# A change to a kernel

A Trainium2 kernel in Tile for eight cores. Each change is traced through the code before it is run; then its result is given, and at the end why.

## The inputs

From the reference program:

~~~python
kernel_name = 'mk_decoder_preln_d1_seqx_r4_b51232'
~~~

The reference program's inputs, by name, type and shape, before any split over the cores:

~~~text
x: bfloat16 [4, 512, 512]
fside_BxS2xS2_0: bfloat16 [4, 512, 512]
ctx_1024: bfloat16 [4, 512, 256]
L0_attn_w_qa: bfloat16 [512, 384]
L0_attn_q_norm_w: bfloat16 [384]
L0_attn_w_qb: bfloat16 [384, 3072]
L0_attn_w_kva: bfloat16 [512, 192]
L0_attn_kv_norm_w: bfloat16 [128]
L0_attn_w_kvb: bfloat16 [128, 4096]
L0_attn_w_o: bfloat16 [2048, 512]
L0_ffn_router_w: bfloat16 [8, 512]
L0_ffn_w1: bfloat16 [8, 512, 128]
L0_ffn_w2: bfloat16 [8, 128, 512]
L0_ffn_w3: bfloat16 [8, 512, 128]
~~~

## The kernel

This version passes the check below.

~~~python
import math
from contextlib import ExitStack
import numpy as np
from concourse import bass, mybir
from concourse.libnrt import PhysicalAddress
from concourse.replica_groups import get_dma_mask_from_physical, logical_to_physical_core_id
from concourse.mybir import AluOpType as ALU, ActivationFunctionType as AF, AxisListType as AX
BF = mybir.dt.bfloat16
F32 = mybir.dt.float32
I32 = mybir.dt.int32
def input_shard_spec():
    return {
        "x": (("core_a", "core_b"), None, None),
        "fside_BxS2xS2_0": (("core_a", "core_b"), None, None),
        "ctx_1024": (("core_a", "core_b"), None, None),
    }
def _tables():
    dr = 64
    pos2 = np.arange(0, dr, 2, dtype=np.float32)
    inv = (1.0 / 10000.0 ** (pos2 / dr)).astype(np.float32)
    wl = 2.0 * np.pi / inv
    ramp = np.clip((2048 / wl - 1.0) / 3.0, 0.0, 1.0)
    inv = inv * (1.0 - ramp) + inv / 16.0 * ramp
    fr = np.outer(np.arange(512, dtype=np.float32), inv)
    emb = np.concatenate([fr, fr], axis=-1)
    f = 0.1 * math.log(16.0) + 1.0
    return (np.cos(emb) * f).astype(np.float32), (np.sin(emb) * f).astype(np.float32)
def kernel(tc, ins, outs):
    import ml_dtypes
    nc = tc.nc
    V, S, T, G, SY = nc.vector, nc.scalar, nc.tensor, nc.gpsimd, nc.sync
    bf = ml_dtypes.bfloat16
    SCALE = 1.0 / math.sqrt(192.0)
    MAGIC = float(1.5 * 2 ** 23)
    SAFE = 1e15
    TINY = float(2.0 ** -62)
    x, fs, ctx = ins["x"], ins["fside_BxS2xS2_0"], ins["ctx_1024"]
    out = outs[0]
    OFF = (0, 256, 448, 576)
    cos, sin = _tables()
    qt = np.zeros((2, 128, 2, 256), np.float32)
    kt = np.zeros((128, 2, 512), np.float32)
    mk = np.zeros((2, 128, 64), np.float32)
    am = np.zeros((2, 128, 2, 512), np.float32)
    for hh in range(2):
        kt[hh * 64:hh * 64 + 64, 0] = cos.T
        kt[hh * 64:hh * 64 + 64, 1] = sin.T
    for p in range(2):
        own = 2 * np.arange(256) + p
        for hh in range(2):
            qt[p, hh * 64:hh * 64 + 64, 0] = cos[own].T
            qt[p, hh * 64:hh * 64 + 64, 1] = sin[own].T
        mk[p] = (np.arange(128)[:, None] <= own[None, :64])
        for s in range(2):
            am[p, :, s] = np.where(np.arange(512)[None, :] <= own[s * 128:(s + 1) * 128, None], 0.0, -1e30)
    qt_d = nc.inline_tensor(qt, "qtab")
    kt_d = nc.inline_tensor(kt, "ktab")
    mk_d = nc.inline_tensor(mk.astype(bf), "masktab")
    am_d = nc.inline_tensor(am.astype(bf), "addmask")
    id_d = nc.inline_tensor(np.eye(128, dtype=np.float32).astype(bf), "identbf")
    idf_d = nc.inline_tensor(np.eye(128, dtype=np.float32), "identf")
    rot = np.zeros((128, 128), np.float32)
    for m in range(128):
        if m % 64 < 32:
            rot[m + 32, m] = -1
        else:
            rot[m - 32, m] = 1
    rot_d = nc.inline_tensor(rot.astype(bf), "rottab")
    pid = nc.partition_id()
    par = pid % 2
    b2 = (pid // 2) * 2
    es = ExitStack()
    with es:
        wp = es.enter_context(tc.tile_pool(name="w", bufs=1))
        sb = es.enter_context(tc.tile_pool(name="sb", bufs=1))
        ps = es.enter_context(tc.tile_pool(name="ps", bufs=4, space=bass.MemoryType.PSUM))
        ea = ExitStack()
        wk = ea.enter_context(tc.tile_pool(name="wk", bufs=2))
        sa = ea.enter_context(tc.tile_pool(name="sa", bufs=1))
        def pt(name="pt"):
            return ps.tile([128, 512], F32, tag="a", name=name)
        def ptb(name="ptb"):
            return ps.tile([128, 1024], BF, tag="a", name=name)
        def pt2(name="pt2"):
            return ps.tile([128, 1024], F32, tag="s", bufs=2, name=name)
        xt = [sa.tile([128, 512], BF, name=f"xt{j}") for j in range(4)]
        for j in range(4):
            SY.dma_start(out=xt[j][:], in_=x[0, j * 128:(j + 1) * 128])
        wkva = sa.tile([128, 4, 192], BF, name="wkva")
        SY.dma_start(out=wkva[:], in_=ins["L0_attn_w_kva"].rearrange("(p k) d -> p k d", p=128))
        ident = wp.tile([128, 128], BF, name="ident")
        S.dma_start(out=ident[:], in_=id_d[:, :])
        wqa = sa.tile([128, 4, 384], BF, name="wqa")
        SY.dma_start(out=wqa[:], in_=ins["L0_attn_w_qa"].rearrange("(p k) d -> p k d", p=128))
        qnw = wp.tile([128, 3], BF, name="qnw")
        G.dma_start(out=qnw[:], in_=ins["L0_attn_q_norm_w"].rearrange("(k p) -> p k", p=128))
        kvw = wp.tile([128, 1], BF, name="kvw")
        G.dma_start(out=kvw[:], in_=ins["L0_attn_kv_norm_w"].rearrange("(p k) -> p k", p=128))
        wqbv = ins["L0_attn_w_qb"].rearrange("(k p) d -> p k d", p=128)
        wq = [sa.tile([128, 3, 768], BF, name=f"wq{g}") for g in range(4)]
        ktab = sa.tile([128, 2, 512], F32, name="ktab_s")
        SY.dma_start(out=ktab[:], in_=kt_d[:, :, :])
        SY.dma_start(out=wq[0][:], in_=wqbv[:, :, 0:768])
        wkvb = wp.tile([128, 16, 256], BF, name="wkvb")
        SY.dma_start(out=wkvb[:], in_=ins["L0_attn_w_kvb"].rearrange("p (h d) -> p h d", h=16))
        identf = wp.tile([128, 128], F32, name="identf_s")
        SY.dma_start(out=identf[:], in_=idf_d[:, :])
        rotm = sa.tile([128, 128], BF, name="rotm")
        SY.dma_start(out=rotm[:], in_=rot_d[:, :])
        qtab = sa.tile([128, 2, 256], F32, name="qtab_s")
        SY.dma_start(out=qtab[:], in_=qt_d[bass.ds(par, 1)])
        mask = sa.tile([128, 64], BF, name="mask_s")
        SY.dma_start(out=mask[:], in_=mk_d[bass.ds(par, 1)])
        for g in range(1, 4):
            SY.dma_start(out=wq[g][:], in_=wqbv[:, :, g * 768:(g + 1) * 768])
        fsn = wp.tile([128, 4, 512], BF, name="fsn")
        SY.dma_start(out=fsn[:], in_=fs[0].rearrange("(k p) d -> p k d", p=128))
        dwn = wp.tile([128, 4, 256], BF, name="dwn")
        SY.dma_start(out=dwn[:], in_=ctx[0].rearrange("(k p) d -> p k d", p=128))
        wo = wp.tile([128, 16, 512], BF, name="wo")
        for g in range(2):
            SY.dma_start(out=wo[:, g * 8:g * 8 + 8], in_=ins["L0_attn_w_o"].rearrange("(h p) d -> p h d", p=128)[:, g * 8:g * 8 + 8])
        xg = x[0].rearrange("(i g) d -> g i d", g=2)
        xo = wp.tile([128, 2, 512], BF, name="xo")
        SY.dma_start(out=xo[:], in_=xg[bass.ds(par, 1)].rearrange("g (s p) d -> p (g s) d", p=128))
        rw = wp.tile([8, 512], BF, name="rw")
        SY.dma_start(out=rw[:], in_=ins["L0_ffn_router_w"][:, :])
        w1 = wp.tile([128, 8, 4, 128], BF, name="w1")
        w3 = wp.tile([128, 8, 4, 128], BF, name="w3")
        w2 = wp.tile([128, 8, 512], BF, name="w2")
        for e in (0, 4):
            SY.dma_start(out=w1[:, e:e + 4], in_=ins["L0_ffn_w1"][e:e + 4].rearrange("e (p k) f -> p e (k f)", p=128))
            SY.dma_start(out=w3[:, e:e + 4], in_=ins["L0_ffn_w3"][e:e + 4].rearrange("e (p k) f -> p e (k f)", p=128))
        SY.dma_start(out=w2[:], in_=ins["L0_ffn_w2"].rearrange("e f d -> f e d"))
        junk = wp.tile([128, 512], BF, name="junk")
        V.memset(junk[:], 0.0)
        ones = wp.tile([128, 128], BF, name="ones")
        V.memset(ones[:], 1.0)
        onesf = wp.tile([128, 128], F32, name="onesf")
        G.memset(onesf[:], 1.0)
        epsln = wp.tile([128, 1], F32, name="epsln")
        V.memset(epsln[:], 1e-5)
        epsr = wp.tile([128, 1], F32, name="epsr")
        V.memset(epsr[:], 1e-11)
        tiny = wp.tile([128, 1], F32, name="tiny")
        V.memset(tiny[:], TINY)
        magic = wp.tile([128, 1], F32, name="magic")
        V.memset(magic[:], MAGIC)
        LNEXP, SILU = "natural_log_exp_and_others", "silu_and_others"
        S.preload_act_table_set(LNEXP)
        def table(name, ins):
            with tc.issue_after(ins):
                return S.preload_act_table_set(name)
        qnwf = wp.tile([128, 3], F32, name="qnwf")
        G.tensor_copy(qnwf[:], qnw[:])
        kvwf = wp.tile([128, 1], F32, name="kvwf")
        G.tensor_copy(kvwf[:], kvw[:])
        def rsqrt(o, i, scale, eps, pool):
            t = pool.tile(list(i.shape), F32, tag={512: "f"}.get(i.shape[-1], f"rs{i.shape[-1]}"), bufs={512: 5, 256: 1}.get(i.shape[-1], 2), name="rs")
            S.activation(out=t[:], in_=i, func=AF.Ln, bias=eps[:, 0:1], scale=scale)
            S.activation(out=o, in_=t[:], func=AF.Exp, scale=-0.5)
        def layernorm(o, i, pool):
            st = pool.tile([128, 6], F32, name="st")
            V.bn_stats(st[:], i)
            mv = pool.tile([128, 2], F32, name="mv")
            V.bn_aggr(mv[:], st[:])
            r = pool.tile([128, 1], F32, name="rst")
            rsqrt(r[:], mv[:, 1:2], 1.0, epsln, pool)
            V.tensor_scalar(out=o, in0=i, scalar1=mv[:, 0:1], scalar2=r[:, 0:1], op0=ALU.subtract, op1=ALU.mult)
        def keep_warm(n, ins=None):
            p = pt2("warmup")
            with ExitStack() as st:
                if ins is not None:
                    st.enter_context(tc.issue_after(ins))
                for _ in range(n):
                    T.matmul(p[:, 0:512], ones[:], junk[:], start=True, stop=True, skip_group_check=True)
        keep_warm(8)
        wA = sa.tile([128, 4, 128], BF, name="wA")
        wB = sa.tile([128, 4, 128], BF, name="wB")
        for u in range(2):
            o = 64 * u
            G.tensor_copy(wA[:, :, o:o + 64], wkva[:, :, 128:192])
            G.tensor_scalar(out=wB[:, :, o:o + 32], in0=wkva[:, :, 160:192], scalar1=-1.0, scalar2=None, op0=ALU.mult)
            G.tensor_copy(wB[:, :, o + 32:o + 64], wkva[:, :, 128:160])
        xnT = sa.tile([128, 4, 512], BF, name="xnT")
        vcol = sa.tile([128, 4], F32, name="vcol")
        vcb = sa.tile([128, 4, 4], BF, name="vcb")
        for j in range(4):
            st = wk.tile([128, 6], F32, tag="st", name="st")
            V.bn_stats(st[:], xt[j][:])
            mv = wk.tile([128, 2], F32, name="mv1", bufs=4)
            V.bn_aggr(mv[:], st[:])
            nm = wk.tile([128, 1], F32, name="nm", bufs=4)
            xn = wk.tile([128, 512], BF, name="xn")
            if j % 2:
                V.tensor_scalar(out=xn[:], in0=xt[j][:], scalar1=mv[:, 0:1], scalar2=None, op0=ALU.subtract)
            else:
                V.tensor_scalar(out=nm[:], in0=mv[:, 0:1], scalar1=-1.0, scalar2=None, op0=ALU.mult)
                S.activation(out=xn[:], in_=xt[j][:], func=AF.Identity, bias=nm[:, 0:1])
            G.tensor_copy(vcol[:, j:j + 1], mv[:, 1:2])
            xv = xn[:].rearrange("t (p k) -> t k p", k=4)
            p = ptb()
            for k in range(4):
                last = T.transpose(p[:, k * 128:(k + 1) * 128], xv[:, k], ident[:])
            keep_warm(2, last.ins)
            dst, src = xnT[:, :, j * 128:(j + 1) * 128], p[:, 0:512].rearrange("p (k c) -> p k c", k=4)
            if j % 2:
                V.tensor_copy(dst, src)
            else:
                S.activation(out=dst, in_=src, func=AF.Copy)
        V.tensor_copy(vcb[:, 0], vcol[:])
        V.tensor_tensor(out=vcb[:, 1], in0=vcol[:], in1=vcb[:, 0], op=ALU.subtract)
        V.tensor_scalar(out=vcb[:, 2], in0=vcol[:], scalar1=384e-6, scalar2=None, op0=ALU.mult)
        V.tensor_scalar(out=vcb[:, 3], in0=vcol[:], scalar1=128e-6, scalar2=None, op0=ALU.mult)
        qan = sa.tile([128, 3, 256], BF, name="qan")
        xown = xnT[:].rearrange("p k (i g) -> p k g i", g=2)
        sq3 = wk.tile([128, 3, 256], BF, bufs=1, name="sq3")
        pqq = pt2("pqq")
        pq = [pqq[:, 0:256], pqq[:, 256:512], pqq[:, 512:768]]
        for r in range(3):
            for k in range(4):
                T.matmul(pq[r], wqa[:, k, r * 128:(r + 1) * 128], xown[:, k, bass.ds(par, 1), :], start=(k == 0), stop=(k == 3))
        S.activation(out=sq3[:, 0:2], in_=pqq[:, 0:512].rearrange("p (r q) -> p r q", r=2), func=AF.Square)
        S.activation(out=sq3[:, 2], in_=pqq[:, 512:768], func=AF.Square)
        pss = pt()
        for r in range(3):
            T.matmul(pss[:, 0:256], ones[:], sq3[:, r], start=(r == 0), stop=False, skip_group_check=True)
        idown = ident[:].rearrange("p (i g) -> p g i", g=2)
        for j in range(4):
            T.matmul(pss[:, j * 64:(j + 1) * 64], vcb[:, 2, j:j + 1].to_broadcast([128, 128]), idown[:, bass.ds(par, 1), :], start=False, stop=True, skip_group_check=True)
        rq = wk.tile([128, 256], F32, bufs=1, name="rq")
        rsqrt(rq[:], pss[:, 0:256], 1.0 / 384, epsr, wk)
        for r in range(3):
            V.scalar_tensor_tensor(out=qan[:, r], in0=pq[r], scalar=qnwf[:, r:r + 1], in1=rq[:], op0=ALU.mult, op1=ALU.mult)
        kvT = sa.tile([128, 512], BF, name="kvT")
        krz = [sa.tile([128, 512], BF, name=f"krz{u}") for u in range(2)]
        for u in range(2):
            G.memset(krz[u][:], 0.0)
        pk = pt()
        for k in range(4):
            T.matmul(pk[:], wkva[:, k, 0:128], xnT[:, k], start=(k == 0), stop=(k == 3))
        sq = wk.tile([128, 512], BF, bufs=1, name="sq")
        S.activation(out=sq[:], in_=pk[:], func=AF.Square)
        pss = pt()
        T.matmul(pss[:], ones[:], sq[:], start=True, stop=False, skip_group_check=True)
        for j in range(4):
            T.matmul(pss[:, j * 128:(j + 1) * 128], vcb[:, 3, j:j + 1].to_broadcast([128, 128]), ident[:], start=False, stop=True, skip_group_check=True)
        rk = wk.tile([128, 512], F32, tag="f", bufs=5, name="rk")
        rsqrt(rk[:], pss[:], 1.0 / 128, epsr, wk)
        V.scalar_tensor_tensor(out=kvT[:], in0=pk[:], scalar=kvwf[:, 0:1], in1=rk[:], op0=ALU.mult, op1=ALU.mult)
        pr = pt()
        for j in range(4):
            for i in range(2):
                T.matmul(pr[:, j * 128:(j + 1) * 128], vcb[:, i, j:j + 1].to_broadcast([128, 128]), ident[:], start=(i == 0), stop=(i == 1), skip_group_check=True)
        rr = wk.tile([128, 512], F32, tag="f", bufs=5, name="rr")
        rsqrt(rr[:], pr[:], 1.0, epsln, wk)
        pa, pb = pt(), pt()
        for k in range(4):
            T.matmul(pa[:], wA[:, k], xnT[:, k], start=(k == 0), stop=(k == 3))
        for k in range(4):
            T.matmul(pb[:], wB[:, k], xnT[:, k], start=(k == 0), stop=(k == 3))
        ta = wk.tile([128, 512], F32, tag="f", bufs=5, name="ta")
        tb = wk.tile([128, 512], F32, tag="f", bufs=5, name="tb")
        V.tensor_tensor(out=ta[:], in0=pa[:], in1=ktab[:, 0], op=ALU.mult)
        V.tensor_tensor(out=tb[:], in0=pb[:], in1=ktab[:, 1], op=ALU.mult)
        G.tensor_tensor(out=ta[:], in0=ta[:], in1=tb[:], op=ALU.add)
        for u in range(2):
            V.tensor_tensor(out=krz[u][64 * u:64 * u + 64], in0=ta[64 * u:64 * u + 64], in1=rr[64 * u:64 * u + 64], op=ALU.mult)
        wukT = [sa.tile([128, 8, 128], BF, name=f"wukT{g}") for g in range(2)]
        def wuk(g):
            p = ptb()
            for h in range(8):
                T.transpose(p[:, h * 128:(h + 1) * 128], wkvb[:, g * 8 + h, 0:128], ident[:])
            V.tensor_copy(wukT[g][:], p[:].rearrange("p (h c) -> p h c", h=8))
        qc = [sa.tile([128, 4, 256], BF, name=f"qc{g}") for g in range(4)]
        qr = [sa.tile([128, 2, 256], BF, name=f"qr{g}") for g in range(4)]
        P = [sa.tile([128, 2, 2, 640], BF, tag="P", bufs=3, name=f"P{g}") for g in range(4)]
        att = [sa.tile([128, 4, 256], BF, name=f"att{g}") for g in range(4)]
        wqr = [sa.tile([128, 3, 4, 64], BF, tag="wqr", bufs=2, name=f"wqr{g}") for g in range(4)]
        chk = sa.tile([128, 20], F32, name="chk")
        vn = sa.tile([128, 4, 128], BF, name="vn")
        def Q(g):
            wv = wq[g][:].rearrange("p k (h d) -> p k h d", d=192)
            G.tensor_copy(wqr[g][:], wv[:, :, :, 128:192])
            pr = pt()
            for u in range(2):
                for r in range(3):
                    T.matmul(pr[:, u * 256:(u + 1) * 256], wqr[g][:, r, 2 * u:2 * u + 2].rearrange("p h d -> p (h d)"), qan[:, r], start=(r == 0), stop=(r == 2))
            qraw = wk.tile([128, 2, 256], BF, name="qraw")
            prv = pr[:].rearrange("p (u q) -> p u q", u=2)
            S.activation(out=qraw[:], in_=prv, func=AF.Copy)
            t1 = wk.tile([128, 2, 256], BF, name="rt1")
            V.tensor_tensor(out=t1[:], in0=prv, in1=qtab[:, None, 0].to_broadcast([128, 2, 256]), op=ALU.mult)
            qn = []
            for v in range(2):
                pn = pt()
                for u in range(2):
                    for r in range(3):
                        T.matmul(pn[:, u * 256:(u + 1) * 256], wv[:, r, 2 * v + u, 0:128], qan[:, r], start=(r == 0), stop=(r == 2))
                qn.append(wk.tile([128, 512], BF, name="qn"))
                S.activation(out=qn[v][:], in_=pn[:], func=AF.Copy)
            p2 = pt()
            T.matmul(p2[:], rotm[:], qraw[:].rearrange("p u q -> p (u q)"), start=True, stop=True)
            t2 = wk.tile([128, 2, 256], BF, name="rt2")
            V.tensor_tensor(out=t2[:], in0=p2[:].rearrange("p (u q) -> p u q", u=2), in1=qtab[:, None, 1].to_broadcast([128, 2, 256]), op=ALU.mult)
            V.tensor_tensor(out=qr[g][:], in0=t1[:], in1=t2[:], op=ALU.add)
            for v in range(2):
                pc = pt()
                for u in range(2):
                    T.matmul(pc[:, u * 256:(u + 1) * 256], wukT[g // 2][:, 4 * (g % 2) + 2 * v + u], qn[v][:, u * 256:(u + 1) * 256], start=True, stop=True)
                V.tensor_copy(qc[g][:, 2 * v:2 * v + 2], pc[:].rearrange("p (u q) -> p u q", u=2))
        def SC(g):
            qcv = qc[g][:].rearrange("p (v u) q -> p u v q", u=2)
            for i, kbs in enumerate(((0,), (1,), (2, 3))):
                w = sum(256 - 64 * kb for kb in kbs)
                pp = pt2()
                pv = pp[:].rearrange("p (u z) -> p u z", u=2)[:, :, 0:2 * w].rearrange("p u (v q) -> p u v q", v=2)
                c = {}
                o = 0
                for kb in kbs:
                    n = 256 - 64 * kb
                    c[kb] = pv[:, :, :, o:o + n]
                    o += n
                for kb in kbs:
                    for u in range(2):
                        T.matmul(c[kb][:, u], kvT[:, kb * 128:(kb + 1) * 128], qcv[:, u, :, 64 * kb:256], start=(kb == kbs[0]), stop=False, skip_group_check=True)
                for kb in kbs:
                    for u in range(2):
                        T.matmul(c[kb][:, u], krz[u][:, kb * 128:(kb + 1) * 128], qr[g][:, :, 64 * kb:256], start=False, stop=True, skip_group_check=True)
                S.activation(out=P[g][:, :, :, OFF[kbs[0]]:OFF[kbs[0]] + w], in_=pv, func=AF.Exp, scale=SCALE, accum_out=chk[:, g * 3 + i:g * 3 + i + 1])
                for kb in kbs:
                    m = P[g][:].rearrange("p u v q -> p (u v) q")[:, :, OFF[kb]:OFF[kb] + 64]
                    (V if g == 3 else G).tensor_tensor(out=m, in0=m, in1=mask[:, None, :].to_broadcast([128, 4, 64]), op=ALU.mult)
        def PV(g):
            Pf = P[g][:].rearrange("p u v q -> p (u v) q")
            ac = wk.tile([128, 2, 2, 192], BF, name="ac")
            af = ac[:].rearrange("p u v q -> p (u v) q")
            V.tensor_tensor(out=af, in0=Pf[:, :, 64:256], in1=Pf[:, :, 256:448], op=ALU.add)
            V.tensor_tensor(out=af[:, :, 64:192], in0=af[:, :, 64:192], in1=Pf[:, :, 448:576], op=ALU.add)
            V.tensor_tensor(out=af[:, :, 128:192], in0=af[:, :, 128:192], in1=Pf[:, :, 576:640], op=ALU.add)
            for v in range(2):
                if g < 2:
                    pd, po = pt(), pt()
                    pd, po = pd[:], po[:]
                else:
                    pz = pt2()
                    pd, po = pz[:, 0:512], pz[:, 512:1024]
                dv = pd.rearrange("p (u q) -> p u q", u=2)
                T.matmul(dv[:, :, 0:64], ones[:], P[g][:, :, v, 0:64], start=True, stop=True, skip_group_check=True)
                T.matmul(dv[:, :, 64:256], ones[:], ac[:, :, v], start=True, stop=True, skip_group_check=True)
                ov = po.rearrange("p (u q) -> p u q", u=2)
                for kb in range(4):
                    T.matmul(ov[:, :, 64 * kb:256], vn[:, kb], P[g][:, :, v, OFF[kb]:OFF[kb] + 256 - 64 * kb], start=(kb == 0), stop=(kb == 3), skip_group_check=True)
                ld = wk.tile([128, 512], F32, tag="f", bufs=5, name="ld")
                S.activation(out=ld[:], in_=pd, func=AF.Ln, bias=tiny[:, 0:1])
                rd = wk.tile([128, 512], F32, tag="f", bufs=5, name="rd")
                S.activation(out=rd[:], in_=ld[:], func=AF.Exp, scale=-1.0, accum_out=chk[:, 12 + 2 * g + v:13 + 2 * g + v])
                on = wk.tile([128, 512], BF, name="on")
                V.tensor_tensor(out=on[:], in0=po, in1=rd[:], op=ALU.mult)
                for u in range(2):
                    T.matmul(pd[:, u * 256:(u + 1) * 256], wkvb[:, 4 * g + 2 * v + u, 128:256], on[:, u * 256:(u + 1) * 256], start=True, stop=True, skip_group_check=True)
                V.tensor_copy(att[g][:, 2 * v:2 * v + 2], pd.rearrange("p (u q) -> p u q", u=2))
        def side(wn, nk, tag):
            F = nk * 128
            mx = sb.tile([128, nk], F32, name=f"wmax{tag}")
            for k2 in range(0, nk, 2):
                p = ptb()
                for kk in range(2):
                    for o in range(4):
                        T.transpose(p[:, kk * 512 + o * 128:kk * 512 + (o + 1) * 128], wn[:, o, (k2 + kk) * 128:(k2 + kk + 1) * 128], ident[:])
                V.tensor_reduce(out=mx[:, k2:k2 + 2], in_=p[:].rearrange("p (k c) -> p k c", k=2), axis=AX.X, op=ALU.max, apply_absolute_value=True)
            V.tensor_scalar(out=mx[:], in0=mx[:], scalar1=1e-6, scalar2=None, op0=ALU.max)
            lw = sb.tile([128, nk], F32, name=f"lw{tag}")
            S.activation(out=lw[:], in_=mx[:], func=AF.Ln)
            ab = sb.tile([128, 4, F], BF, name=f"ab{tag}")
            sg = sb.tile([128, 4, F], BF, name=f"sg{tag}")
            for o in range(4):
                S.activation(out=sg[:, o], in_=wn[:, o], func=AF.Sign)
                V.tensor_tensor(out=ab[:, o], in0=wn[:, o], in1=sg[:, o], op=ALU.mult)
            return lw, ab, sg
        wuk(0)
        Q(0)
        p = ptb()
        for k in range(4):
            T.transpose(p[:, k * 128:(k + 1) * 128], kvT[:, k * 128:(k + 1) * 128], ident[:])
        S.activation(out=vn[:], in_=p[:, 0:512].rearrange("p (k c) -> p k c", k=4), func=AF.Copy)
        Q(1)
        SC(0)
        wuk(1)
        Q(2)
        SC(1)
        PV(0)
        Q(3)
        SC(2)
        PV(1)
        lw1, ab1, sg1 = side(fsn, 4, "f")
        SC(3)
        PV(2)
        x1 = [sb.tile([128, 512], F32, name=f"x1{s}") for s in range(2)]
        xn2 = [sb.tile([128, 512], F32, name=f"xn2{s}") for s in range(2)]
        axn = [sb.tile([128, 512], F32, name=f"axn{s}") for s in range(2)]
        sxn = [sb.tile([128, 512], BF, name=f"sxn{s}") for s in range(2)]
        am2 = sb.tile([128, 2, 4], F32, name="am2")
        def after_attention(s, acc):
            st = wk.tile([128, 6], F32, tag="st", name="st")
            V.bn_stats(st[:], acc)
            mv = wk.tile([128, 2], F32, tag="mv", name="mv")
            V.bn_aggr(mv[:], st[:])
            r = wk.tile([128, 2], F32, tag="rst2", name="r")
            rsqrt(r[:, 0:1], mv[:, 1:2], 1.0, epsln, wk)
            if s:
                V.tensor_scalar(out=r[:, 1:2], in0=mv[:, 0:1], scalar1=r[:, 0:1], scalar2=-1.0, op0=ALU.mult, op1=ALU.mult)
                S.activation(out=xn2[s][:], in_=acc, func=AF.Identity, scale=r[:, 0:1], bias=r[:, 1:2])
            else:
                V.tensor_scalar(out=xn2[s][:], in0=acc, scalar1=mv[:, 0:1], scalar2=r[:, 0:1], op0=ALU.subtract, op1=ALU.mult)
            p = pt()
            for k in range(4):
                last = T.transpose(p[:, k * 128:(k + 1) * 128], xn2[s][:, k * 128:(k + 1) * 128], identf[:])
            if s:
                keep_warm(8, last.ins)
            V.tensor_reduce(out=am2[:, s], in_=p[:].rearrange("p (k c) -> p k c", k=4), axis=AX.X, op=ALU.max, apply_absolute_value=True)
            S.activation(out=axn[s][:], in_=xn2[s][:], func=AF.Abs)
            S.activation(out=sxn[s][:], in_=xn2[s][:], func=AF.Sign)
            S.activation(out=x1[s][:], in_=acc, func=AF.Copy)
        def W(s, hs):
            for h in hs:
                T.matmul(wacc[s][:], att[h // 4][:, h % 4, s * 128:(s + 1) * 128], wo[:, h], start=(h == 0), stop=False, skip_group_check=True)
        wacc = [pt(), pt()]
        W(0, range(8))
        W(1, range(8))
        lw2, ab2, sg2 = side(dwn, 2, "d")
        p = ptb()
        rv = rw[:].rearrange("e (p k) -> e k p", k=4)
        for k in range(4):
            T.transpose(p[:, k * 8:(k + 1) * 8], rv[:, k], ident[0:8, 0:8])
        rwT = wp.tile([128, 4, 8], BF, name="rwT")
        V.tensor_copy(rwT[:], p[:, 0:32].rearrange("p (k e) -> p k e", k=4))
        PV(3)
        W(0, range(8, 12))
        W(1, range(8, 12))
        cs = sa.tile([128, 1], F32, name="cs")
        V.tensor_reduce(out=cs[:], in_=chk[:], axis=AX.X, op=ALU.add)
        pc = pt()
        T.matmul(pc[:, 0:1], onesf[:], cs[:], start=True, stop=True)
        okf = sa.tile([128, 1], F32, name="okf")
        V.tensor_scalar(out=okf[:], in0=pc[:, 0:1], scalar1=SAFE, scalar2=None, op0=ALU.is_le)
        oki = sa.tile([128, 1], I32, name="oki")
        V.tensor_copy(oki[:], okf[:])
        for s in range(2):
            W(s, range(12, 16))
            last = T.matmul(wacc[s][:], ident[:], xo[:, s], start=False, stop=True, skip_group_check=True)
        keep_warm(12, last.ins)
        for s in range(2):
            after_attention(s, wacc[s][:])
        ok = nc.values_load(oki[0:1, 0:1], min_val=0, max_val=1)
        with tc.If(ok == 0, preferred_fallthrough_block=True):
            amk = sa.tile([128, 2, 512], BF, name="amk")
            SY.dma_start(out=amk[:], in_=am_d[bass.ds(par, 1)])
            for s in range(2):
                n = 256 * (s + 1)
                acc = pt("acc")
                for h in range(16):
                    g, v, u = h // 4, (h % 4) // 2, h % 2
                    sl = slice(s * 128, (s + 1) * 128)
                    p = pt()
                    T.matmul(p[:, 0:n], qc[g][:, h % 4, sl], kvT[:, 0:n], start=True, stop=False)
                    T.matmul(p[:, 0:n], qr[g][:, v, sl], krz[u][:, 0:n], start=False, stop=True)
                    t = wk.tile([128, 512], F32, tag="f", bufs=5, name="ft")
                    V.tensor_tensor(out=t[:, 0:n], in0=p[:, 0:n], in1=amk[:, s, 0:n], op=ALU.add)
                    mm = wk.tile([128, 4], F32, name="fm")
                    V.tensor_reduce(out=mm[:, 0:1], in_=t[:, 0:n], axis=AX.X, op=ALU.max)
                    V.tensor_scalar(out=t[:, 0:n], in0=t[:, 0:n], scalar1=mm[:, 0:1], scalar2=None, op0=ALU.subtract)
                    e = wk.tile([128, 512], F32, tag="f", bufs=5, name="fe")
                    S.activation(out=e[:, 0:n], in_=t[:, 0:n], func=AF.Exp, scale=SCALE, accum_out=mm[:, 2:3])
                    V.reciprocal(mm[:, 3:4], mm[:, 2:3])
                    eb = wk.tile([128, 512], BF, tag="on", name="fb")
                    V.tensor_scalar(out=eb[:, 0:n], in0=e[:, 0:n], scalar1=mm[:, 3:4], scalar2=None, op0=ALU.mult)
                    p = ptb()
                    for kb in range(n // 128):
                        T.transpose(p[:, kb * 128:(kb + 1) * 128], eb[:, kb * 128:(kb + 1) * 128], ident[:])
                    et = wk.tile([128, 512], BF, tag="qn", name="fet")
                    V.tensor_copy(et[:, 0:n], p[:, 0:n])
                    po = pt()
                    for kb in range(n // 128):
                        T.matmul(po[:, 0:128], vn[:, kb], et[:, kb * 128:(kb + 1) * 128], start=(kb == 0), stop=(kb == n // 128 - 1))
                    on = wk.tile([128, 256], BF, name="fon", bufs=1)
                    V.tensor_copy(on[:, 0:128], po[:, 0:128])
                    T.matmul(po[:, 128:256], wkvb[:, h, 128:256], on[:, 0:128], start=True, stop=True, skip_group_check=True)
                    V.tensor_copy(on[:, 128:256], po[:, 128:256])
                    T.matmul(acc[:, 0:512], on[:, 128:256], wo[:, h], start=(h == 0), stop=False, skip_group_check=True)
                T.matmul(acc[:, 0:512], ident[:], xo[:, s], start=False, stop=True, skip_group_check=True)
                after_attention(s, acc[:, 0:512])
        ea.close()
        wk = es.enter_context(tc.tile_pool(name="wk2", bufs=2, reuse_waits="tile"))
        sb = es.enter_context(tc.tile_pool(name="sb2", bufs=1, reuse_waits="tile"))
        def exchange_max(mine, n, g):
            every = sb.tile([128, 8, g * n], F32, name=f"ev{n}")
            send = mine[:].rearrange("p g f -> p (g f)") if g > 1 else mine[:]
            with tc.collective(replica_groups=[list(range(8))], shared_outs=[every[:]], sems=1) as cc:
                (recv,) = cc.sems
                cc.remote_dma_broadcast_einops(every[:], send, remote_sem=recv, repeat="R p f -> S p R f")
                cc.wait_inc(recv, 16, acquire=[every[:]])
            m = sb.tile([128, n], F32, name=f"evm{n}")
            V.tensor_reduce(out=m[:], in_=every[:, bass.ds(b2, 2), :].rearrange("p r (g f) -> p f (r g)", g=g), axis=AX.X, op=ALU.max)
            return m
        def smooth(mine, lw, n, m):
            m = exchange_max(mine, n, m)
            V.tensor_scalar(out=m[:], in0=m[:], scalar1=1e-6, scalar2=None, op0=ALU.max)
            d = sb.tile([128, n], F32, name=f"sm_d{n}")
            S.activation(out=d[:], in_=m[:], func=AF.Ln)
            V.tensor_tensor(out=d[:], in0=d[:], in1=lw[:], op=ALU.subtract)
            V.tensor_scalar(out=d[:], in0=d[:], scalar1=2.0 * math.log(1e-6), scalar2=None, op0=ALU.max)
            s2 = sb.tile([128, 2, n], F32, name=f"sm_s{n}")
            S.activation(out=s2[:, 1], in_=d[:], func=AF.Exp, scale=-0.5)
            last = S.activation(out=s2[:, 0], in_=d[:], func=AF.Exp, scale=0.5)
            rows = [None, None]
            for q in (1, 0):
                p = pt()
                for k in range(n):
                    T.matmul(p[:, k * 128:(k + 1) * 128], s2[:, q, k:k + 1].to_broadcast([128, 128]), identf[:], start=True, stop=True, skip_group_check=True)
                rows[q] = p
            return rows, last
        def quant_a(absv, row, F, sc, tag):
            y = wk.tile([128, F], F32, tag=f"qy{tag}", bufs=6, name="qy")
            am = wk.tile([128, 2], F32, tag=f"qm{tag}", bufs=6, name="qm")
            V.tensor_tensor_reduce(out=y[:], in0=absv, in1=row, op0=ALU.mult, op1=ALU.max, scale=1.0, scalar=0.0, accum_out=am[:, 0:1])
            V.tensor_scalar(out=sc, in0=am[:, 0:1], scalar1=1e-6, scalar2=1.0 / 127.0, op0=ALU.max, op1=ALU.mult)
            V.reciprocal(am[:, 1:2], sc)
            S.activation(out=y[:], in_=y[:], func=AF.Identity, scale=am[:, 1:2], bias=magic[:, 0:1])
            return y
        def quant_b(y, sgn, F, oT, tag, warm=0):
            r = wk.tile([128, F], BF, tag=f"qb{tag}", bufs=6, name="qb")
            V.tensor_scalar(out=r[:], in0=y[:], scalar1=MAGIC, scalar2=127.0, op0=ALU.subtract, op1=ALU.min)
            V.tensor_tensor(out=r[:], in0=r[:], in1=sgn, op=ALU.mult)
            p = ptb()
            nk = F // 128
            for k in range(nk):
                last = T.transpose(p[:, k * 128:(k + 1) * 128], r[:, k * 128:(k + 1) * 128], ident[:])
            keep_warm(warm, last.ins)
            S.activation(out=oT, in_=p[:, 0:F].rearrange("p (k c) -> p k c", k=nk), func=AF.Copy)
        def quant_all(F, xs, ws, irow, srow, tag, after_x=None, after_w=None, depth=2):
            res, pend = None, []
            items = [(t, irow) for t in xs] + [(t, srow) for t in ws]
            for i, (t, row) in enumerate(items):
                pend.append((quant_a(t[0], row, F, t[2], tag), t))
                if i == len(xs) - 1 and after_x:
                    res = after_x()
                if len(pend) > depth:
                    y, u = pend.pop(0)
                    quant_b(y, u[1], F, u[3], tag, F // 170)
            if after_w:
                res = after_w()
            for i, (y, u) in enumerate(pend):
                quant_b(y, u[1], F, u[3], tag, F // 170 if i < len(pend) - 1 else 0)
            return res
        def rowcast(col, n, name):
            p = pt()
            for k in range(n):
                T.matmul(p[:, k * 128:(k + 1) * 128], col[:, k:k + 1].to_broadcast([128, 128]), identf[:], start=True, stop=True, skip_group_check=True)
            r = sb.tile([128, n * 128], F32, name=name)
            return r, S.activation(out=r[:], in_=p[:, 0:n * 128], func=AF.Copy)
        (srow, irow), last = smooth(am2, lw1, 4, 2)
        table(SILU, last.ins)
        xqT = sb.tile([128, 4, 256], BF, name="xqT")
        wqT = [sb.tile([128, 4, 128], BF, name=f"wqT{o}") for o in range(4)]
        xsc = sb.tile([128, 2], F32, name="xsc")
        wsc = sb.tile([128, 4], F32, name="wsc")
        xrow, _ = quant_all(
            512,
            [(axn[s][:], sxn[s][:], xsc[:, s:s + 1], xqT[:, :, s * 128:(s + 1) * 128]) for s in range(2)],
            [(ab1[:, o], sg1[:, o], wsc[:, o:o + 1], wqT[o][:]) for o in (0, 2, 1, 3)],
            irow[:], srow[:], 4, lambda: rowcast(xsc, 2, "xrow"))
        hp = pt2("hp")
        gt = sb.tile([128, 2, 256], F32, name="gt")
        ut = sb.tile([128, 2, 256], F32, name="ut")
        aT = sb.tile([128, 2, 256], F32, name="aT")
        for i in range(2):
            for z in range(2):
                for k in range(4):
                    T.matmul(hp[:, i * 512 + z * 256:i * 512 + z * 256 + 256], wqT[i + 2 * z][:, k], xqT[:, k], start=(k == 0), stop=(k == 3), skip_group_check=True)
            for z, dst in ((0, gt), (1, ut)):
                V.scalar_tensor_tensor(out=dst[:, i], in0=hp[:, i * 512 + z * 256:i * 512 + z * 256 + 256], scalar=wsc[:, i + 2 * z:i + 2 * z + 1], in1=xrow[:], op0=ALU.mult, op1=ALU.mult)
            sg = wk.tile([128, 256], F32, name="sg")
            last = S.activation(out=sg[:], in_=gt[:, i], func=AF.Silu)
            V.tensor_tensor(out=aT[:, i], in0=sg[:], in1=ut[:, i], op=ALU.mult)
        table(LNEXP, last.ins)
        ama = sb.tile([128, 2], F32, name="ama")
        V.tensor_reduce(out=ama[:], in_=aT[:], axis=AX.X, op=ALU.max, apply_absolute_value=True)
        aab = [sb.tile([128, 256], F32, name=f"aab{s}") for s in range(2)]
        asg = [sb.tile([128, 256], BF, name=f"asg{s}") for s in range(2)]
        for s in range(2):
            p = pt()
            for i in range(2):
                last = T.transpose(p[:, i * 128:(i + 1) * 128], aT[:, i, s * 128:(s + 1) * 128], identf[:])
            if s:
                keep_warm(6, last.ins)
            S.activation(out=aab[s][:], in_=p[:, 0:256], func=AF.Abs)
            S.activation(out=asg[s][:], in_=p[:, 0:256], func=AF.Sign)
        (srow, irow), _ = smooth(ama, lw2, 2, 1)
        aqT = sb.tile([128, 2, 256], BF, name="aqT")
        dqT = sb.tile([128, 2, 512], BF, name="dqT")
        asc = sb.tile([128, 2], F32, name="asc")
        dsc = sb.tile([128, 4], F32, name="dsc")
        drow, _ = quant_all(
            256,
            [(aab[s][:], asg[s][:], asc[:, s:s + 1], aqT[:, :, s * 128:(s + 1) * 128]) for s in range(2)],
            [(ab2[:, o], sg2[:, o], dsc[:, o:o + 1], dqT[:, :, o * 128:(o + 1) * 128]) for o in range(4)],
            irow[:, 0:256], srow[:, 0:256], 2, after_w=lambda: rowcast(dsc, 4, "drow"))
        xhT = [sb.tile([128, 4, 128], BF, name=f"xhT{s}") for s in range(2)]
        gg = [sb.tile([128, 8], BF, name=f"gg{s}") for s in range(2)]
        lgs = []
        x2 = [sb.tile([128, 512], F32, name=f"x2{s}") for s in range(2)]
        px = [pt(), pt()]
        for s in range(2):
            for k in range(2):
                last = T.matmul(px[s][:], aqT[:, k, s * 128:(s + 1) * 128], dqT[:, k], start=(k == 0), stop=(k == 1))
        keep_warm(14, last.ins)
        for s in range(2):
            p = px[s]
            t = wk.tile([128, 512], F32, name="t2")
            with ExitStack() as st:
                if s:
                    st.enter_context(tc.issue_after(prev.ins))
                V.scalar_tensor_tensor(out=t[:], in0=p[:], scalar=asc[:, s:s + 1], in1=drow[:], op0=ALU.mult, op1=ALU.mult)
            V.tensor_tensor(out=x2[s][:], in0=t[:], in1=x1[s][:], op=ALU.add)
            st6 = wk.tile([128, 6], F32, name="st")
            V.bn_stats(st6[:], x2[s][:])
            mv = wk.tile([128, 2], F32, name="mv")
            prev = V.bn_aggr(mv[:], st6[:])
            r3 = wk.tile([128, 1], F32, name="rst")
            t1 = wk.tile([128, 1], F32, name="rs1")
            S.activation(out=t1[:], in_=mv[:, 1:2], func=AF.Ln, bias=epsln[:, 0:1])
            last = S.activation(out=r3[:], in_=t1[:], func=AF.Exp, scale=-0.5)
            xn3 = wk.tile([128, 512], F32, name="xn3")
            V.tensor_scalar(out=xn3[:], in0=x2[s][:], scalar1=mv[:, 0:1], scalar2=r3[:, 0:1], op0=ALU.subtract, op1=ALU.mult)
            xv = xn3[:].rearrange("t (p k) -> t k p", k=4)
            p = pt()
            for k in range(4):
                T.transpose(p[:, k * 128:(k + 1) * 128], xv[:, k], identf[:])
            pv = p[:].rearrange("p (k c) -> p k c", k=4)
            S.activation(out=xhT[s][:], in_=pv, func=AF.Copy)
            xlT = wk.tile([128, 4, 128], BF, name="xlT")
            V.tensor_tensor(out=xlT[:], in0=pv, in1=xhT[s][:], op=ALU.subtract)
            pl = pt()
            for i, src in enumerate((xhT[s], xlT)):
                for k in range(4):
                    T.matmul(pl[:, 0:8], src[:, k], rwT[:, k], start=(i + k == 0), stop=(i == 1 and k == 3))
            lg = wk.tile([128, 8], F32, name="lg")
            V.tensor_copy(lg[:], pl[:, 0:8])
            lgs.append(lg)
        silu_set = table(SILU, last.ins)
        es.enter_context(tc.issue_after(silu_set.ins))
        for s in range(2):
            lg = lgs[s]
            m8 = wk.tile([128, 8], F32, name="m8")
            V.max(out=m8[:], in_=lg[:])
            df = wk.tile([128, 4], F32, name="df")
            V.tensor_tensor(out=df[:, 0:1], in0=m8[:, 0:1], in1=m8[:, 1:2], op=ALU.subtract)
            S.activation(out=df[:, 1:2], in_=df[:, 0:1], func=AF.Tanh, scale=0.5)
            V.tensor_scalar(out=df[:, 2:3], in0=df[:, 1:2], scalar1=-0.5, scalar2=0.5, op0=ALU.mult, op1=ALU.add)
            g1 = wk.tile([128, 8], F32, name="g1")
            V.tensor_scalar(out=g1[:], in0=lg[:], scalar1=m8[:, 1:2], scalar2=df[:, 2:3], op0=ALU.is_ge, op1=ALU.mult)
            g2 = wk.tile([128, 8], F32, name="g2")
            V.tensor_scalar(out=g2[:], in0=lg[:], scalar1=m8[:, 0:1], scalar2=df[:, 1:2], op0=ALU.is_ge, op1=ALU.mult)
            V.tensor_tensor(out=gg[s][:], in0=g1[:], in1=g2[:], op=ALU.add)
        ov = out.rearrange("b (s q g) d -> b g s q d", g=2, q=128)
        parts = []
        every = [sb.tile([128, 7, w], BF, name=f"every{i}") for i, w in enumerate((512, 256, 256))]
        for s in range(2):
            nd = 1 + s
            w = 512 // nd
            py = [pt("py") for _ in range(nd)]
            hTs = []
            for eh in range(2):
                pz = pt2("pz")
                for e in range(4):
                    for k in range(4):
                        T.matmul(pz[:, e * 128:(e + 1) * 128], w1[:, eh * 4 + e, k], xhT[s][:, k], start=(k == 0), stop=(k == 3), skip_group_check=True)
                sl = wk.tile([128, 512], F32, name="sl")
                S.activation(out=sl[:], in_=pz[:, 0:512], func=AF.Silu)
                pg = pt("pg")
                for e in range(4):
                    T.matmul(pg[:, e * 128:(e + 1) * 128], gg[s][:, eh * 4 + e:eh * 4 + e + 1].to_broadcast([128, 128]), ident[:], start=True, stop=True, skip_group_check=True)
                t1 = wk.tile([128, 512], F32, name="t1")
                V.tensor_tensor(out=t1[:], in0=pg[:], in1=sl[:], op=ALU.mult)
                for e in range(4):
                    for k in range(4):
                        T.matmul(pz[:, 512 + e * 128:512 + (e + 1) * 128], w3[:, eh * 4 + e, k], xhT[s][:, k], start=(k == 0), stop=(k == 3), skip_group_check=True)
                hT = wk.tile([128, 4, 128], BF, name="hT")
                V.tensor_tensor(out=hT[:], in0=pz[:, 512:1024].rearrange("p (e t) -> p e t", e=4), in1=t1[:].rearrange("p (e t) -> p e t", e=4), op=ALU.mult)
                hTs.append(hT)
            for eh in range(2):
                for c in range(nd):
                    for e in range(4 * eh, 4 * eh + 4):
                        T.matmul(py[c][:, 0:w], hTs[eh][:, e % 4], w2[:, e, c * w:(c + 1) * w], start=(e == 0), stop=(e == 7), skip_group_check=True)
            for c in range(nd):
                sl = slice(c * w, (c + 1) * w)
                res = sb.tile([128, w], BF, name=f"res{s}{c}")
                V.tensor_tensor(out=res[:], in0=py[c][:, 0:w], in1=x2[s][:, sl], op=ALU.add)
                parts.append((s, sl, res))
        def core(arm, rank):
            phys = logical_to_physical_core_id(arm.logical - arm.logical % 8 + rank)
            return phys, PhysicalAddress.from_phys(phys, node_id=arm.node_id_4)
        with tc.collective(replica_groups=[list(range(8))], shared_outs=[e[:] for e in every], sems=len(parts)) as cc:
            for arm in tc.SwitchCoreId([mybir.EngineType.Pool, mybir.EngineType.SP, mybir.EngineType.Activation], n=128):
                rank = arm.logical % 8
                root, pa = core(arm, 0)
                if rank:
                    for sem, e, (s, sl, res) in zip(cc.sems, every, parts):
                        cc.remote_dma(e[:, rank - 1], res[:], remote_sem=sem, pid=pa.pnc, routing_id=pa.rid,
                                      dma_engine_mask=get_dma_mask_from_physical(int(arm) % 128, root))
                else:
                    cc.wait_entry_barrier(synchronizes=[e[:] for e in every])
                    n = sum(get_dma_mask_from_physical(core(arm, r)[0], root).bit_count() for r in range(1, 8))
                    for sem, e in zip(cc.sems, every):
                        cc.wait_inc(sem, n, acquire=[e[:]])
                    for e, (s, sl, res) in zip(every, parts):
                        (SY if s == 0 else G).dma_start(out=ov[0, 0, s, :, sl], in_=res[:])
                        SY.dma_start(out=ov[0, 1, s, :, sl], in_=e[:, 0])
                        for b in range(1, 4):
                            (G if s and b == 3 else S if b % 2 else SY).dma_start(out=ov[b, :, s, :, sl].rearrange("g q d -> q g d"), in_=e[:, 2 * b - 1:2 * b + 1])
~~~

## The check

Each version is built for the chip and then run in the instruction-level simulator with its race detector on. The run must end, and the outputs must be finite and agree with the reference within bounds. A version can fail by a data race, a semaphore race, a deadlock, NaN or inf, wrong values, a read of memory that it has not written, or a refusal by the build. The simulator fills memory that was never written with NaN and refuses most reads of bytes that still belong to an earlier tile. Tile gives a tile its slot at its first write; tiles of one tag take their slots in the order in which the code first writes them, while other ready work may be reordered; a deadlock over slots is found when the kernel is built.

## Change 1, to the kernel above

~~~diff
--- before.py
+++ after.py
@@ -449,47 +449,53 @@
         for s in range(2):
             W(s, range(12, 16))
             last = T.matmul(wacc[s][:], ident[:], xo[:, s], start=False, stop=True, skip_group_check=True)
-        keep_warm(12, last.ins)
+        ok = nc.values_load(oki[0:1, 0:1], min_val=0, max_val=1)
+        with tc.If(ok == 0, preferred_fallthrough_block=True):
+            wkvb2 = wkvb[:].rearrange("p (a u) d -> p a u d", u=2)
+            wo2 = wo[:].rearrange("p (a u) d -> p a u d", u=2)
+            amk = sa.tile([128, 2, 512], BF, name="amk")
+            SY.dma_start(out=amk[:], in_=am_d[bass.ds(par, 1)])
+            qcf = sa.tile([128, 8, 2, 256], BF, name="qcf")
+            qrf = sa.tile([128, 8, 256], BF, name="qrf")
+            for g in range(4):
+                V.tensor_copy(qcf[:, 2 * g:2 * g + 2], qc[g][:].rearrange("p (v u) q -> p v u q", u=2))
+                V.tensor_copy(qrf[:, 2 * g:2 * g + 2], qr[g][:])
+            for s in range(2):
+                T.matmul(wacc[s][:], ident[:], xo[:, s], start=True, stop=False, skip_group_check=True)
+            with tc.For_i(0, 8, 1) as gv:
+                for u in range(2):
+                    for s in range(2):
+                        n = 256 * (s + 1)
+                        sl = slice(s * 128, (s + 1) * 128)
+                        p = pt()
+                        T.matmul(p[:, 0:n], qcf[:, bass.ds(gv, 1), u, sl], kvT[:, 0:n], start=True, stop=False)
+                        T.matmul(p[:, 0:n], qrf[:, bass.ds(gv, 1), sl], krz[u][:, 0:n], start=False, stop=True)
+                        t = wk.tile([128, 512], F32, tag="f", bufs=5, name="ft")
+                        V.tensor_tensor(out=t[:, 0:n], in0=p[:, 0:n], in1=amk[:, s, 0:n], op=ALU.add)
+                        mm = wk.tile([128, 4], F32, name="fm")
+                        V.tensor_reduce(out=mm[:, 0:1], in_=t[:, 0:n], axis=AX.X, op=ALU.max)
+                        V.tensor_scalar(out=t[:, 0:n], in0=t[:, 0:n], scalar1=mm[:, 0:1], scalar2=None, op0=ALU.subtract)
+                        e = wk.tile([128, 512], F32, tag="f", bufs=5, name="fe")
+                        S.activation(out=e[:, 0:n], in_=t[:, 0:n], func=AF.Exp, scale=SCALE, accum_out=mm[:, 2:3])
+                        V.reciprocal(mm[:, 3:4], mm[:, 2:3])
+                        eb = wk.tile([128, 512], BF, tag="on", name="fb")
+                        V.tensor_scalar(out=eb[:, 0:n], in0=e[:, 0:n], scalar1=mm[:, 3:4], scalar2=None, op0=ALU.mult)
+                        p = ptb()
+                        for kb in range(n // 128):
+                            T.transpose(p[:, kb * 128:(kb + 1) * 128], eb[:, kb * 128:(kb + 1) * 128], ident[:])
+                        et = wk.tile([128, 512], BF, tag="qn", name="fet")
+                        V.tensor_copy(et[:, 0:n], p[:, 0:n])
+                        po = pt()
+                        for kb in range(n // 128):
+                            T.matmul(po[:, 0:128], vn[:, kb], et[:, kb * 128:(kb + 1) * 128], start=(kb == 0), stop=(kb == n // 128 - 1))
+                        on = wk.tile([128, 256], BF, name="fon", bufs=1)
+                        V.tensor_copy(on[:, 0:128], po[:, 0:128])
+                        T.matmul(po[:, 128:256], wkvb2[:, bass.ds(gv, 1), u, 128:256], on[:, 0:128], start=True, stop=True, skip_group_check=True)
+                        V.tensor_copy(on[:, 128:256], po[:, 128:256])
+                        T.matmul(wacc[s][:], on[:, 128:256], wo2[:, bass.ds(gv, 1), u], start=False, stop=True, skip_group_check=True)
+        keep_warm(12)
         for s in range(2):
             after_attention(s, wacc[s][:])
-        ok = nc.values_load(oki[0:1, 0:1], min_val=0, max_val=1)
-        with tc.If(ok == 0, preferred_fallthrough_block=True):
-            amk = sa.tile([128, 2, 512], BF, name="amk")
-            SY.dma_start(out=amk[:], in_=am_d[bass.ds(par, 1)])
-            for s in range(2):
-                n = 256 * (s + 1)
-                acc = pt("acc")
-                for h in range(16):
-                    g, v, u = h // 4, (h % 4) // 2, h % 2
-                    sl = slice(s * 128, (s + 1) * 128)
-                    p = pt()
-                    T.matmul(p[:, 0:n], qc[g][:, h % 4, sl], kvT[:, 0:n], start=True, stop=False)
-                    T.matmul(p[:, 0:n], qr[g][:, v, sl], krz[u][:, 0:n], start=False, stop=True)
-                    t = wk.tile([128, 512], F32, tag="f", bufs=5, name="ft")
-                    V.tensor_tensor(out=t[:, 0:n], in0=p[:, 0:n], in1=amk[:, s, 0:n], op=ALU.add)
-                    mm = wk.tile([128, 4], F32, name="fm")
-                    V.tensor_reduce(out=mm[:, 0:1], in_=t[:, 0:n], axis=AX.X, op=ALU.max)
-                    V.tensor_scalar(out=t[:, 0:n], in0=t[:, 0:n], scalar1=mm[:, 0:1], scalar2=None, op0=ALU.subtract)
-                    e = wk.tile([128, 512], F32, tag="f", bufs=5, name="fe")
-                    S.activation(out=e[:, 0:n], in_=t[:, 0:n], func=AF.Exp, scale=SCALE, accum_out=mm[:, 2:3])
-                    V.reciprocal(mm[:, 3:4], mm[:, 2:3])
-                    eb = wk.tile([128, 512], BF, tag="on", name="fb")
-                    V.tensor_scalar(out=eb[:, 0:n], in0=e[:, 0:n], scalar1=mm[:, 3:4], scalar2=None, op0=ALU.mult)
-                    p = ptb()
-                    for kb in range(n // 128):
-                        T.transpose(p[:, kb * 128:(kb + 1) * 128], eb[:, kb * 128:(kb + 1) * 128], ident[:])
-                    et = wk.tile([128, 512], BF, tag="qn", name="fet")
-                    V.tensor_copy(et[:, 0:n], p[:, 0:n])
-                    po = pt()
-                    for kb in range(n // 128):
-                        T.matmul(po[:, 0:128], vn[:, kb], et[:, kb * 128:(kb + 1) * 128], start=(kb == 0), stop=(kb == n // 128 - 1))
-                    on = wk.tile([128, 256], BF, name="fon", bufs=1)
-                    V.tensor_copy(on[:, 0:128], po[:, 0:128])
-                    T.matmul(po[:, 128:256], wkvb[:, h, 128:256], on[:, 0:128], start=True, stop=True, skip_group_check=True)
-                    V.tensor_copy(on[:, 128:256], po[:, 128:256])
-                    T.matmul(acc[:, 0:512], on[:, 128:256], wo[:, h], start=(h == 0), stop=False, skip_group_check=True)
-                T.matmul(acc[:, 0:512], ident[:], xo[:, s], start=False, stop=True, skip_group_check=True)
-                after_attention(s, acc[:, 0:512])
         ea.close()
         wk = es.enter_context(tc.tile_pool(name="wk2", bufs=2, reuse_waits="tile"))
         sb = es.enter_context(tc.tile_pool(name="sb2", bufs=1, reuse_waits="tile"))
~~~

### Trace

1. The diff, in order.
 - `keep_warm(12, last.ins)` leaves its place. A later `keep_warm(12)` without an anchor replaces it, on PSUM tag "s".
 - `values_load(oki...)` and the `tc.If` move ahead of `after_attention`.
 - New views `wkvb2` and `wo2`; `amk` stays in `sa`.
 - New `sa` tiles: `qcf` [128,8,2,256] BF and `qrf` [128,8,256] BF, filled by eight VectorE copies.
 - The fallback restarts `wacc[s]` with the `xo` identity matmul, then runs `For_i(0, 8, 1)` over `gv` with `u` and `s` unrolled. It uses PSUM tag "a" and `wk` tags "f", "fm", "on", "qn", "fon".
 - `after_attention` is now called once per `s`, after the If; the old fallback with `acc = pt("acc")` and its own call goes.

2. Index mapping. The old head was `h = 4g + 2v + u`. With `gv = 2g + v`, `h = 2*gv + u`. `qcf[:, 2 * g:2 * g + 2]` receives `qc[g]` viewed as (v,u), so `qcf[:, gv, u]` is `qc[g][:, 2v+u]`. For gv=0, u=1 this is head 1; for gv=3, u=0 it is g=1, v=1, head 6; for gv=7, u=1 it is g=3, v=1, head 15. `qrf[:, gv]` is `qr[g][:, v]`, whose 128 partitions carry both u halves; `krz[u]` zeroes the other half. `wkvb2[:, gv, u]` is head 2*gv+u, and likewise `wo2`. Every head is visited once.

3. Accumulation in `wacc`. Does the restart erase the fast-path sum? `start=True` clears the bank's written bits over all four quadrants and overwrites all 512 columns with the `xo` term, as the Trainium skill's PSUM page says of `first_mm`. The 16 following matmuls use `start=False`, so each adds. `wacc[0]` and `wacc[1]` occupy different banks, and two live tiles never share one. The sum is residual plus 16 heads, which equals the old `acc`. `stop=True` on each is harmless on the chip, since that page says `last_mm` behaves as 0x0. Closed.

4. PSUM slots. Tag "a" has 4 one-bank slots and tag "s" 2 two-bank slots, 8 banks in all. `wacc` holds two of "a". Each unrolled body takes `p`, `ptb`, `po` from the remaining two. `p` is last read by the `V.tensor_tensor` into `t`, `ptb` by the copy to `et`, `po` by the copy into `on[:, 128:256]`. When `po` is first written, `p` is already read, so two slots serve. `pc` was last read by `okf`, before the branch. No slot cycle appears. `after_attention` afterwards asks for one `pt()` at a time, released by the `tensor_reduce`.

5. `wk` slots in one body. "f" has 5 and takes `ft` and `fe`; "fm" has 2; "on" and "qn" have 2; "fon" has 1. The next body's `fon` first write waits for the matmul on `on[:, 128:256]`, which depends on nothing later. Closed.

6. Operands. `on`, `eb` and `et` are SBUF BF tiles; matmuls write PSUM F32; transposes of BF go to `ptb`. `qcf[:, bass.ds(gv, 1), u, sl]` leaves [128,1,128], 128 columns with unit inner step, offset by a register. The kernel already uses register offsets as moving operands (`xown[..., bass.ds(par, 1), :]`); a register offset for a stationary operand is new, and the Trainium skill does not say whether the builder takes it. Partitions still come from dim 0. `qcf` and `qrf` are wholly written before the loop: g=0..3 gives rows 0..7.

7. Order around the branch. `oki` is written by `V.tensor_copy(oki[:], okf[:])` before `values_load`. If the branch is skipped, `wacc` holds the fast sum, finished with the `xo` matmul. `after_attention` reads `wacc` on both paths after the If, and Tile's dependency tracking covers PE to Vector. `keep_warm(12)` overwrites a fresh "s" tile that nobody reads.

8. Space. `qcf` is 8·2·256·2 = 8192 B and `qrf` 8·256·2 = 4096 B per partition, 12288 B more in `sa`. Is there room? The pools `wp`, `sb`, `sa` and `wk` are all open until `ea.close()`, so the sum is formed, small tiles padded to 32 B.
 - `wp`: ident 256, qnw/kvw 64, wkvb 8192, identf 512, fsn 4096, dwn 2048, wo 16384, xo 2048, rw 1024, w1/w3/w2 24576, junk 1024, ones 256, onesf 512, four constants 128, qnwf/kvwf 64, rwT 64: 61248.
 - `sb`: side f 8256, side d 4160, x1, xn2, axn 12288, sxn 2048, am2 32: 26784.
 - `sa` before: xt 4096, wkva 1536, wqa 3072, wq 18432, ktab 4096, rotm 256, qtab 2048, mask 128, wA/wB 2048, xnT 4096, vcol/vcb 64, qan 1536, kvT 1024, krz 2048, wukT 4096, qc 8192, qr 4096, P 3·5120 = 15360, att 8192, wqr 3072, chk 96, vn 1024, cs/okf/oki 96, amk 2048: 90752.
 - `wk`: st 64, mv1/nm 256, xn 2048, sq3 1536, rq and rs256 2048, "f" 5·2048 = 10240, sq 1024, qraw, rt1, rt2, qn 8192, ac 3072, on 2048, rs1/mv/rst2/fm 256, fon 512: 31296.

9. Before the change: 61248 + 26784 + 90752 + 31296 = 210080 B. The Trainium skill's SBUF page gives 224 KiB active less 16 KiB of descriptor scratch, about 208 KiB = 212992 B. The passing kernel fits with 2912 B to spare, which agrees with its constants such as `bufs=1` on `fon` and three slots for `P`. After the change: 222368 B, 9376 B over.

10. Does anything give those bytes back? The diff removes no SBUF tile: `amk`, `ft`, `fe`, `fb`, `fet`, `fon` and `fm` all remain. `qcf` and `qrf` have their own names, so by the default-tag rule they share no slot with `qc` or with early dead tiles such as `xt` or `wq`. `wk2` and `sb2` open only after `ea.close()`. The If does not help, as its tiles need addresses at build time whether or not the branch runs. Only without the scratch reserve, against 229376 B, would the sum fit, and the kernel issues GpSimd DMAs that use that reserve.

11. Weighing. The mapping, the accumulation, the PSUM slots and the ordering close. The space does not: 12288 B are added to pools with about 2.9 KB free. That is met at build time, ahead of any run and on every schedule. The register-offset stationary operand is a lesser, open point that would also surface in the build. The forecast is a refusal for lack of SBUF space.

Verdict before the run: the build refuses it (chance of passing: 17 in 100).

### Result

The version was refused by the build.

~~~text
ValueError: Not enough space for pool "sa" with 100.625 kb per partition, max_allocated=0 in MemoryType.SB. There was 91.3125 kb per partition left
Pool allocated at kernel.py:89
~~~

## Trying a fix

Steps 8 to 10 found this fault: the 100.625 kb asked for by pool "sa" is step 8's 90752 B plus 12288 B for `qcf` and `qrf`. Against 91.3125 kb left, a repair must free 9536 B; storing the queries once frees 12288 B.

~~~diff
--- before.py
+++ after.py
@@ -273,6 +273,8 @@
                 T.transpose(p[:, h * 128:(h + 1) * 128], wkvb[:, g * 8 + h, 0:128], ident[:])
             V.tensor_copy(wukT[g][:], p[:].rearrange("p (h c) -> p h c", h=8))
-        qc = [sa.tile([128, 4, 256], BF, name=f"qc{g}") for g in range(4)]
-        qr = [sa.tile([128, 2, 256], BF, name=f"qr{g}") for g in range(4)]
+        qcf = sa.tile([128, 16, 256], BF, name="qcf")
+        qrf = sa.tile([128, 8, 256], BF, name="qrf")
+        qc = [qcf[:, 4 * g:4 * g + 4] for g in range(4)]
+        qr = [qrf[:, 2 * g:2 * g + 2] for g in range(4)]
         P = [sa.tile([128, 2, 2, 640], BF, tag="P", bufs=3, name=f"P{g}") for g in range(4)]
         att = [sa.tile([128, 4, 256], BF, name=f"att{g}") for g in range(4)]
@@ -456,9 +458,5 @@
             amk = sa.tile([128, 2, 512], BF, name="amk")
             SY.dma_start(out=amk[:], in_=am_d[bass.ds(par, 1)])
-            qcf = sa.tile([128, 8, 2, 256], BF, name="qcf")
-            qrf = sa.tile([128, 8, 256], BF, name="qrf")
-            for g in range(4):
-                V.tensor_copy(qcf[:, 2 * g:2 * g + 2], qc[g][:].rearrange("p (v u) q -> p v u q", u=2))
-                V.tensor_copy(qrf[:, 2 * g:2 * g + 2], qr[g][:])
+            qcv = qcf[:].rearrange("p (a u) q -> p a u q", u=2)
             for s in range(2):
                 T.matmul(wacc[s][:], ident[:], xo[:, s], start=True, stop=False, skip_group_check=True)
@@ -469,5 +467,5 @@
                         sl = slice(s * 128, (s + 1) * 128)
                         p = pt()
-                        T.matmul(p[:, 0:n], qcf[:, bass.ds(gv, 1), u, sl], kvT[:, 0:n], start=True, stop=False)
+                        T.matmul(p[:, 0:n], qcv[:, bass.ds(gv, 1), u, sl], kvT[:, 0:n], start=True, stop=False)
                         T.matmul(p[:, 0:n], qrf[:, bass.ds(gv, 1), sl], krz[u][:, 0:n], start=False, stop=True)
                         t = wk.tile([128, 512], F32, tag="f", bufs=5, name="ft")
~~~

Pool "sa" returns to 90752 B against 93504 B left, so it fits. `qc[g]` and `qr[g]` become slices of two shared tiles; `qcv[:, gv, u]` is head 2*gv + u, as the eight copies gave. The new risk is dependencies inside one tile, which follow program order. The larger risk was hidden by the refusal: a stationary operand with a register offset and an extra dimension of size 1 may be refused or mishandled in the loop. Chance of passing: 66 in 100.

The patched version passed the check.

The run confirms that the version with one copy of the queries builds, its stationary operands with register offsets included, and passes; the patched version was not run on a chip. The patch cures the fault for the check. It gives up the eight copies and the separate tiles `qc[g]` and `qr[g]`, not the loop. The run does not show that the fallback's head mapping was exercised.

## Why change 1 failed

The rule that decides is in the message: a pool must fit in the bytes left for it. Each new tile here has a tag of its own and so takes new bytes, and tiles declared under the `tc.If` count like all others. Before the change the fallback read `qc[g]` and `qr[g]` in place, so the queries were stored once and 2752 B stayed free.

On a chip. The build refuses this version, so no program exists and nothing reaches a chip.

The trace in hindsight. Steps 8 to 10 decided it, by the real cause.

Step 9 is slightly off, and step 11 repeats it as "about 2.9 KB free": "2912 B to spare" is 2752 B and "9376 B over" is 9536 B by the message. The listed tiles of the other pools recount to the trace's 119328 B, so the 160 B lie outside the printed tiles or in the assumed 212992 B limit.

The register-offset stationary operand left open in step 6 is settled for the builder: the patched version keeps `bass.ds(gv, 1)` there. The closing of the PSUM slots agrees with that version's build. The loop itself runs only where `ok` is 0, and nothing printed shows that the check's inputs reach it, so the pass need not have tested the mapping and the accumulation.

To carry over. When a change adds separately named tiles to a pool, add up the bytes of all the pools open at the same time, with every tag's slots and with tiles inside a conditional included, and compare the sum with the space there is. Here the new tiles only repeated data that the pool already held, so one tile with per-group slices could serve both uses.
